# A change to a kernel

A Trainium2 kernel in raw Bass. Each change is traced through the code before it is run; then its result is given, and at the end why.

## The inputs

From the reference program:

~~~python
kernel_name = 'mk_decoder_preln_d1_seqx_r4_5ef8a4'
~~~

The reference program's inputs, by name, type and shape:

~~~text
x: float32 [16, 256, 512]
ctx_2048: float32 [16, 256, 512]
L0_attn_wq: float32 [512, 512]
L0_attn_wk: float32 [32, 512]
L0_attn_wv: float32 [32, 512]
L0_attn_wo: float32 [512, 512]
L0_attn_k_compress_w: float32 [8, 32]
L0_attn_v_compress_w: float32 [8, 32]
L0_attn_k_decompress_w: float32 [32, 8]
L0_attn_v_decompress_w: float32 [32, 8]
L0_xattn_w: float32 [512]
L0_xattn_u: float32 [512]
L0_ffn_w_gate: float32 [2048, 512]
L0_ffn_w_up: float32 [2048, 512]
L0_ffn_w_down: float32 [512, 2048]
L0_ffn_ln_weight: float32 [2048]
~~~

## The kernel

This version passes the check below. Parts that the changes do not touch are left out, as marked.

~~~python
import numpy as np
import concourse.bass as bass
from concourse import mybir
from concourse.alu_op_type import AluOpType as ALU
fp32 = mybir.dt.float32
bf16 = mybir.dt.bfloat16
ACT = mybir.ActivationFunctionType
AX = mybir.AxisListType
B, S, D = 16, 256, 512
H, HD, MLA = 16, 32, 8
I = 2048
P = 128
NT = S // P
# ... lines 14 to 20 stand in the diff
NF = I // FN
MAGIC = 12582912.0
LN_EPS, RMS_EPS, QUANT_EPS, SUM_EPS = 1e-5, 1e-6, 1e-5, 1e-8
U_LOW, U_HIGH = -80.0, 64.0
class Event:
    def __init__(self, nc, name, per=1, unit=1):
        self.sem, self.per, self.unit = nc.alloc_semaphore(name), per, unit
    def at(self, b, k=None):
        return self.unit * (self.per * b + (self.per if k is None else k + 1))
def build(nc, a, out, k_scratch, v_scratch):
    def sb(name, shape, dt=fp32):
        return nc.alloc_sbuf_tensor(name, shape, dt)
    ident = sb("ident", [P, P])
    ident_bf = sb("ident_bf", [P, P], bf16)
    blend = sb("blend", [P, OUTS])
# ... lines 36 to 53 left out
    w_mean = sb("w_mean", [P, 3])
    w_scale = sb("w_scale", [P, 3])
    ext = sb("ext", [P, 2, 2, 2 * B])
    ext1 = sb("ext1", [P, 4])
    ext_all = sb("ext_all", [P, 4])
    grid = sb("grid", [P, 3, 2])
# ... lines 60 to 76 stand in the diff
    rows = sb("rows", [P, 3, NT, D])
    x_rows = [rows[:, k] for k in range(3)]
    sums = sb("sums", [P, 6 * NC * S])
    GG = sums[:, 0:2 * NC * S].rearrange("p (c n s) -> p c n s", c=NC, n=2)
    state = sums[:, 2 * NC * S:2 * NC * S + 2 * NC * (S + 1)].rearrange("p (c n s) -> p c n s", c=NC, n=2)
    DEN, NUM = 0, 1
    at_soft = 2 * NC * S + 2 * NC * (S + 1)
    soft = sums[:, at_soft:at_soft + NC * OUTS].rearrange("p (c q) -> p c q", c=NC)
    amax = sb("amax", [P, 2, NT])
    q_tok = sb("q_tok", [P, NT, D], bf16)
    qT = sb("qT", [P, NC, S], bf16)
# ... lines 88 to 98 left out
    col = [{n: fs[:, t, NF + k:NF + k + 1] for k, n in enumerate(col_names)} for t in range(NT)]
    x_in = [rows[:, 0:2], wide[:, 1:3, :].rearrange("p u (t d) -> p u t d", t=NT)]
    xT_in = [sums[:, k * 2 * NC * S:(k + 1) * 2 * NC * S].rearrange("p (u c s) -> p u c s", u=2, c=NC)
             for k in range(3)]
    cursor = [0]
    def small(rows, n):
        at = cursor[0]
        cursor[0] += n
        return arena[0:rows, at:at + n]
# ... lines 108 to 121 stand in the diff
                w_down[:, :, :].rearrange("p (k c) n -> p k (c n)", k=NC)]
    GATE, UP, DOWN = 0, 1, 2
    def w_chunk(m, k):
        return work[:, k * I:(k + 1) * I]
    stats = {n: (sb(f"stats_{n}", [P, k, 6]), sb(f"mv_{n}", [P, k, 2]), sb(f"rstd_{n}", [P, k]))
             for n, k in (("x", 2 * NT), ("att", NT), ("wkv", NT))}
    bank = [nc.alloc_psum_tensor(f"bank{k}", [P, 512], fp32) for k in range(8)]
    bank_bf = [bank[k][:, :].bitcast(bf16) for k in range(8)]
    def in_bank(k, c):
        return bank[k][:, :].rearrange("p (c s) -> p c s", c=c)
    sc = {n: wkv_s[:, k, :] for k, n in enumerate(("grow", "decay", "u", "bonus", "shift"))}
    PAIRS = B // 2
    TOK_BANK = (1, 7)
    def event(name, per=1, unit=1):
        return Event(nc, name, per, unit)
    first_loads, large_loads = event("first_loads", 6, 16), event("large_loads", 2, 16)
    const_loads = event("const_loads", 5, 16)
    x_loaded = [[event(f"x_loaded{k}{u}", unit=16) for u in both] for k in both]
    x_in_loaded = [event(f"x_in_loaded{k}", 2, 16) for k in range(3)]
    trig_stored = [event(f"trig_stored{k}", unit=16) for k in both]
# ... lines 142 to 151 stand in the diff
        event(n) for n in ("wkv_mean", "wkv_centred", "wq_mean", "wq_centred")]
    wq_loaded = event("wq_loaded", unit=16)
    key_kv, key_roped, grow_made, grow_kept = [event(n) for n in ("key_kv", "key_roped", "grow_made", "grow_kept")]
    key_grown, key_raw, key_ext = event("key_grown", 2), event("key_raw", 2), event("key_ext", 2)
    w_summed, w_round, w_bound, w_tern = [
        [event(f"{n}{m}", NC) for m in range(3)] for n in ("w_summed", "w_round", "w_bound", "w_tern")]
    w_col, w_all, w_mean_set, w_scale_set = [
        [event(f"{n}{m}") for m in range(3)] for n in ("w_col", "w_all", "w_mean_set", "w_scale_set")]
    wkv_const, wkv_tabs = event("wkv_const", 5), event("wkv_tabs", 2)
# ... lines 161 to 168 stand in the diff
    normed, wo_made = event("normed", 3 * NC), event("wo_made", NT)
    x1_set, x1_bn, x1_mv, x1_var, x1_rstd, x1_norm = [
        event(n, k) for n, k in (("x1_set", NT), ("x1_bn", NT), ("x1_mv", NT), ("x1_var", 1), ("x1_rstd", 1),
                                 ("x1_norm", NT))]
    key_T, exp_set, value_set = event("key_T"), event("exp_set", NC), event("value_set")
    den_first, first_set, state_set, joined = event("den_first"), event("first_set"), event("state_set", 2 * NC), event("joined", NC)
    den_logged, den_inverted, refined, y_part, y_set = [
        event(n, 2) for n in ("den_logged", "den_inverted", "refined", "y_part", "y_set")]
    y_T, x2_set, x2_bn, x2_mv, x2_var, x2_rstd = [
        event(n, k) for n, k in (("y_T", NT), ("x2_set", NT), ("x2_bn", NT), ("x2_mv", NT), ("x2_var", 1),
                                 ("x2_rstd", 1))]
    f_norm, f_peak, f_deq, f_scale, f_square, f_scaled, f_quant = [
        event(n, k) for n, k in (("f_norm", NT), ("f_peak", 3), ("f_deq", 2), ("f_scale", 1), ("f_square", 2),
                                 ("f_scaled", NT), ("f_quant", NT))]
# ... lines 183 to 189 left out
    hid_turned = [[event(f"hid_turned{t}{k}", unit=16) for k in both] for t in range(NT)]
    def sq_before(t, n):
        return (0, NF * t + n - 2) if n >= 2 else (1 - t, NF * (1 - t) + n + 2)
    def sync_program(sy):
        def load_x(j, u):
            if j >= 2:
                sy.wait_ge(key_bn.sem, key_bn.at(j - 2))
            sy.dma_start(x_in[j % 2][:, u], a["x"][2 * j + u].rearrange("(t p) d -> p t d", p=P)).then_inc(
                x_loaded[j % 2][u].sem, 16)
        def load_columns(j, u):
            if j >= 3:
                sy.wait_ge(key_kv.sem, key_kv.at(j - 3))
            sy.dma_start(xT_in[j % 3][:, u], a["xT"][2 * j + u].rearrange("(c p) s -> p c s", p=P)).then_inc(
# ... lines 203 to 209 stand in the diff
                sy.wait_ge(w_tern[m - 1].sem, w_tern[m - 1].at(0, k))
            dst = w_chunk(m, k)
            sy.dma_start(dst.rearrange("p (c n) -> p c n", n=D) if m == DOWN else dst, mats[m][k]).then_inc(
                w_loaded[m][k].sem, 16)
        def load_residual(b):
            if b == 0:
                sy.wait_ge(key_bn.sem, key_bn.at(PAIRS - 2))
            if b >= 3:
                for t in range(NT):
                    sy.wait_ge(out_stored[t].sem, out_stored[t].at(b - 3))
# ... lines 220 to 226 stand in the diff
                sy.wait_ge(k_set.sem, k_set.at(b - 1))
                sy.wait_ge(v_set.sem, v_set.at(b - 1))
                sy.wait_ge(roped.sem, roped.at(b - 1))
# ... lines 230 to 244 stand in the diff
                sy.wait_ge(up_made.sem, up_made.at(w - 1))
            for t in range(NT):
                sy.dma_start(qT[:, :, t * P:(t + 1) * P], q_tok[:, t, :], transpose=True).then_inc(tok_T.sem, 16)
        def turn_hidden(f, t, k):
            sy.wait_ge(h_quant.sem, h_quant.at(f, t))
            if f:
                sy.wait_ge(down_made.sem, down_made.at(f - 1, t))
            half = slice(k * NI // 2, (k + 1) * NI // 2)
            sy.dma_start(hid_T[:, t, half, :], hid_q[:, t, k * I // 2:(k + 1) * I // 2], transpose=True).then_inc(
                hid_turned[t][k].sem, 16)
        def store(f, t):
            sy.wait_ge(out_set.sem, out_set.at(f, t))
            sy.dma_start(out[f].rearrange("(t p) d -> t p d", p=P)[t], x_rows[f % 3][:, t, :]).then_inc(out_stored[t].sem, 16)
        def next_queries(b):
            if b + 1 < B:
                load_queries(b + 1)
        def next_keys(b):
            if b + 1 < B:
                load_keys(b + 1)
        def next_residual(b):
            if b + 1 < B:
                load_residual(b + 1)
        def next_values(b):
            if b + 1 < B:
                load_values(b + 1)
        for j in range(PAIRS):
            for u in both:
# ... lines 272 to 275 left out
            if j == 3:
                sy.dma_start(wq_sb[:, :, :], a["wqT"].rearrange("(c p) n -> p c n", p=P)).then_inc(wq_loaded.sem, 16)
        load_queries(0)
        load_keys(0)
        load_residual(0)
        for j in (PAIRS - 2, PAIRS - 1):
            store_trig(j)
        for k in range(NC):
            load_weights(GATE, k)
        load_values(0)
        for k in range(NC):
            load_weights(UP, k)
        for i in range(B + 2):
# ... lines 289 to 294 stand in the diff
                turn_hidden(f, 0, 1)
                turn_hidden(f, 1, 0)
                turn_hidden(f, 1, 1)
                store(f, 0)
                store(f, 1)
            if i == 0:
                load_weights(DOWN, 0)
                load_weights(DOWN, 1)
                load_weights(DOWN, 2)
                load_weights(DOWN, 3)
            if do_wkv:
                turn_tokens(w)
            if do_att:
                next_keys(b)
                next_residual(b)
                next_values(b)
        for t in range(NT):
            sy.wait_ge(out_stored[t].sem, out_stored[t].at(B - 1))
    def tensor_program(te):
        def keys_project(j):
            te.wait_ge(x_in_loaded[j % 3].sem, x_in_loaded[j % 3].at(j // 3))
            if j == 0:
                te.wait_ge(wkv_centred.sem, wkv_centred.at(0))
            if j >= 2:
                te.wait_ge(key_roped.sem, key_roped.at(j - 2))
            for c in range(NC):
                last = te.matmul(in_bank(4 + j % 2, 2)[0:3 * HD], wkv_sb[:, c, :], xT_in[j % 3][:, :, c, :],
                                 start=c == 0, stop=c == NC - 1)
            last.then_inc(key_kv.sem, 1)
        def keys_spread(j):
# ... lines 325 to 328 left out
            for n in range(2 * NT):
                last = te.transpose(bank[2 + j % 2][0:3 * HD, n * P:(n + 1) * P],
                                    rs[:, n:n + 1].to_broadcast([P, 3 * HD]), ident[:, :])
            last.then_inc(key_spread.sem, 1)
        def keys_grow(j):
            roped = roped_kv[j % 2]
# ... lines 335 to 343 stand in the diff
                    at = n * 2 * HD
                    last = te.matmul(bank[TOK_BANK[j % 2]][:, at:at + 2 * HD].rearrange("p (g e) -> p g e", g=2),
                                     roped[:, u, t * P:(t + 1) * P], by, start=n == 0, stop=True,
                                     skip_group_check=True)
            last.then_inc(key_grown.sem, 1)
        def column_means(dst, weights, made):
            for c in range(NC):
                last = te.matmul(dst, ones_mean, weights[:, c, :], start=c == 0, stop=c == NC - 1)
            last.then_inc(made.sem, 1)
# ... lines 353 to 360 stand in the diff
                keys_project(j)
                keys_spread(j)
            if j == 1:
                te.wait_ge(grow_kept.sem, grow_kept.at(0))
            if j:
                keys_grow(j - 1)
            if j == PAIRS - 2:
                te.wait_ge(wq_loaded.sem, wq_loaded.at(0))
                column_means(bank[0][:, :], wq_sb, wq_mean)
        def queries(b, k):
            te.wait_ge(xT_loaded.sem, xT_loaded.at(b))
            if b == 0:
                te.wait_ge(wq_centred.sem, wq_centred.at(0))
                te.wait_ge(key_raw.sem, key_raw.at(PAIRS - 2))
            if b:
                te.wait_ge(x1_set.sem, x1_set.at(b - 1, k))
            for n in (2 * k, 2 * k + 1):
                for c in range(NC):
                    last = te.matmul(in_bank(k, 2)[:, n % 2, :], wq_sb[:, c, n * P:(n + 1) * P], xT[:, c, :],
                                     start=c == 0, stop=c == NC - 1)
            last.then_inc(q_made.sem, 1)
        def scores(b, c):
            if c == 0:
                if b:
                    te.wait_ge(exp_set.sem, exp_set.at(b - 1))
# ... lines 386 to 418 stand in the diff
                te.wait_ge(large_loads.sem, large_loads.at(0))
            for c in range(NC):
                last = te.matmul(bank[t][:, :], heads_T[:, c, t * P:(t + 1) * P], wo_sb[:, c, :],
                                 start=c == 0, stop=c == NC - 1)
            last.then_inc(wo_made.sem, 1)
        def wkv_keys(b):
            if b:
                te.wait_ge(x2_set.sem, x2_set.at(b - 1))
            for t in range(NT):
                te.wait_ge(x1_key.sem, x1_key.at(b, t))
                for c in range(NC):
                    last = te.transpose(in_bank(2 + c // 2, 2)[:, c % 2, t * P:(t + 1) * P],
                                        tok[:, t, c * P:(c + 1) * P], ident[:, :])
            last.then_inc(key_T.sem, 1)
        def wkv_back(w, t):
            te.wait_ge(y_set.sem, y_set.at(w))
            if w + 1 < B:
                te.wait_ge(normed.sem, normed.at(w + 1, 3 * (3 - t) + 1))
            for c in range(NC):
                last = te.transpose(in_bank(3 - t, NC)[:, c, :], GG[:, c, NUM, t * P:(t + 1) * P], ident[:, :])
            last.then_inc(y_T.sem, 1)
        def gate_up(f, t, n):
            cols = slice(n * FN, (n + 1) * FN)
            for m, made in ((0, gate_made), (1, up_made)):
                k = 2 * (NF * t + n) + m
                if k == 0:
                    if f == 0:
                        te.wait_ge(w_tern[UP].sem, w_tern[UP].at(0))
# ... lines 447 to 455 left out
                for c in range(NC):
                    last = te.matmul(bank[4 + k % 4][:, :], qT[:, c, t * P:(t + 1) * P], w_up_gate[:, m, c, cols],
                                     start=c == 0, stop=c == NC - 1)
                last.then_inc(made.sem, 1)
        def down(f, t, k):
# ... lines 461 to 464 left out
            for c in range(k * NI // 2, (k + 1) * NI // 2):
                last = te.matmul(bank[6 + t][:, :], hid_T[:, t, c, :], w_down[:, c, :],
                                 start=c == 0, stop=c == NI - 1)
            if k:
                last.then_inc(down_made.sem, 1)
        te.wait_ge(const_loads.sem, const_loads.at(0))
        te.wait_ge(win_set.sem, win_set.at(0))
        for i in range(B + 2):
            b, w, f = i, i - 1, i - 2
            do_att, do_wkv, do_ffn = b < B, 0 <= w < B, f >= 0
# ... lines 475 to 519 left out
    def scalar_program(se):
        se.dma_start(wkv_sb, a["wkvT"].rearrange("(c p) n -> p c n", p=P)).then_inc(first_loads.sem, 16)
        for dst, src in ((squeeze_T, "squeeze_T"), (grow_k, "grow_k"), (grow_v, "grow_v"), (ident[:, :], "ident"),
                         (rope_kv, "rope_kv")):
            se.dma_start(dst, a[src]).then_inc(first_loads.sem, 16)
        def keep_raw(j):
            if j >= 2:
# ... lines 527 to 535 stand in the diff
            se.copy(raw[j % 2], grown).then_inc(key_raw.sem, 1)
            se.wait_ge(key_raw.sem, key_raw.at(j))
            se.dma_start(v_scratch[2 * j:2 * j + 2].rearrange("u p n -> p u n"), v_raw[j % 2]).then_inc(
                kv_stored[j % 2].sem, 16)
        def sum_weights(m, k):
            before = (m, k - 1) if k else (m - 1, NC - 1) if m else None
# ... lines 542 to 551 left out
            keep_raw(j)
            if j == 1:
                wkv_tables()
        def set_keys(b):
            se.wait_ge(kv_grid.sem, kv_grid.at(b))
            if b == 0:
# ... lines 558 to 570 stand in the diff
                    se.wait_ge(num_made.sem, num_made.at(b - 1))
                elif c == 0 and j == 0:
                    for k in both:
# ... lines 574 to 580 stand in the diff
                se.wait_ge(normed.sem, normed.at(b - 1, 3 * c + 2))
            se.wait_ge(den_made.sem, den_made.at(b, c))
            se.activation(soft[:, c, :], bank[c][:, 0:OUTS], ACT.Ln, bias=sum_eps[:, :]).then_inc(
                logged.sem, 1)
        def inverses(b, c):
            se.wait_ge(logged.sem, logged.at(b, c))
            se.activation(soft[:, c, :], soft[:, c, :], ACT.Exp, scale=-1.0).then_inc(inverted.sem, 1)
        def wkv_logs(w, k):
            cs = slice(2 * k, 2 * k + 2)
            se.wait_ge(joined.sem, joined.at(w))
            se.activation(state[:, cs, DEN, 1:], GG[:, cs, DEN, :], ACT.Ln).then_inc(den_logged.sem, 1)
        def wkv_inverses(w, k):
            cs = slice(2 * k, 2 * k + 2)
            se.wait_ge(den_logged.sem, den_logged.at(w, k))
            se.activation(state[:, cs, DEN, 1:], state[:, cs, DEN, 1:], ACT.Exp, scale=-1.0).then_inc(
                den_inverted.sem, 1)
        def scale_tokens(w):
            se.wait_ge(f_norm.sem, f_norm.at(w))
            se.wait_ge(f_scale.sem, f_scale.at(w))
            for t in range(NT):
                se.activation(tok_f[:, t, :], tok_f[:, t, :], ACT.Copy, scale=amax[:, 1, t:t + 1]).then_inc(
                    f_scaled.sem, 1)
        def scale_hidden(f, t):
            se.wait_ge(z_set.sem, z_set.at(f, NF * t + NF - 1))
            se.wait_ge(h_scale.sem, h_scale.at(f, 4 * t + 3))
            se.activation(hid_w[:, t, :], hid_w[:, t, :], ACT.Copy, scale=col[t]["qscale"]).then_inc(h_scaled.sem, 1)
        def exps(b):
# ... lines 608 to 610 left out
            for c in range(NC):
                se.activation(GG[:, c, DEN, :], in_bank(2 + c // 2, 2)[:, c % 2, :], ACT.Exp,
                              bias=sc["shift"][:, c:c + 1]).then_inc(exp_set.sem, 1)
        def silu(f, t, n):
# ... lines 615 to 619 left out
            se.activation(gated[:, n % 2, :], bank[4 + 2 * (n % 2)][:, :], ACT.Silu,
                          scale=deq[:, 0, t:t + 1]).then_inc(silu_set.sem, 1)
# ... lines 622 to 625 left out
        for i in range(B + 2):
            b, w, f = i, i - 1, i - 2
            do_att, do_wkv, do_ffn = b < B, 0 <= w < B, f >= 0
# ... lines 629 to 681 left out
            if i == 0:
                sum_weights(UP, 0)
                sum_weights(UP, 1)
                sum_weights(UP, 2)
                sum_weights(UP, 3)
# ... lines 687 to 690 left out
    def vector_program(ve):
        ve.memset(minus_half[:, :], -0.5).then_inc(eps_set.sem, 1)
        ve.memset(rms_eps[:, :], RMS_EPS).then_inc(eps_set.sem, 1)
        ve.memset(sum_eps[:, :], SUM_EPS).then_inc(eps_set.sem, 1)
        ve.memset(ln_eps[:, :], LN_EPS).then_inc(eps_set.sem, 1)
        ve.memset(ones_mean, 1.0 / D).then_inc(eps_set.sem, 1)
        def keys_stats(j):
# ... lines 698 to 700 left out
            for u in both:
# ... lines 702 to 707 left out
            ve.memset(spare[:, :], 0.0)
            for n in range(2 * NT):
                ve.bn_aggr(mv[:, n, :], st[:, n, :]).then_inc(key_mv.sem, 1)
        def keys_centre():
            ve.wait_ge(wkv_mean.sem, wkv_mean.at(0))
# ... lines 713 to 719 stand in the diff
                             op=ALU.subtract).then_inc(wq_centred.sem, 1)
        def keys_rope(j):
            ve.wait_ge(key_spread.sem, key_spread.at(j))
            if j >= 2:
                ve.wait_ge(trig_stored[j % 2].sem, trig_stored[j % 2].at(j // 2 - 1))
            ve.tensor_tensor(rope_rows[j % 2], in_bank(2 + j % 2, 2)[0:3 * HD],
                             rope_kv.unsqueeze(1).to_broadcast([3 * HD, 2, S]), op=ALU.mult).then_inc(
# ... lines 727 to 731 left out
            ve.tensor_tensor(roped_kv[j % 2], in_bank(4 + j % 2, 2)[0:3 * HD], rope_rows[j % 2], op=ALU.mult).then_inc(
                key_roped.sem, 1)
        def keys_ext(j):
            ve.wait_ge(key_raw.sem, key_raw.at(j))
# ... lines 736 to 738 left out
        def round_weights(m, k):
            ve.wait_ge(w_scale_set[m].sem, w_scale_set[m].at(0))
            ve.wait_ge(w_summed[m].sem, w_summed[m].at(0))
            ve.tensor_scalar(w_chunk(m, k), w_chunk(m, k), w_scale[:, m:m + 1], MAGIC, ALU.mult, ALU.add).then_inc(
# ... lines 743 to 749 left out
        def wkv_constants():
# ... lines 751 to 755 left out
            ve.tensor_tensor(sc["u"], u_, sc["grow"], op=ALU.add).then_inc(wkv_const.sem, 1)
            ve.wait_ge(wkv_const.sem, wkv_const.at(0, 2))
            ve.tensor_scalar(sc["u"], sc["u"], U_HIGH, U_LOW, ALU.min, ALU.max).then_inc(wkv_const.sem, 1)
            ve.wait_ge(wkv_const.sem, wkv_const.at(0, 3))
            ve.tensor_scalar(sc["shift"], sc["u"], -1.0, 0.0, ALU.mult, ALU.min).then_inc(wkv_const.sem, 1)
# ... lines 761 to 771 stand in the diff
            ve.wait_ge(w_summed[m].sem, w_summed[m].at(0))
            ve.tensor_reduce(abs_sum[:, m:m + 1], abs_sums[:, m, :], AX.X, ALU.add).then_inc(w_col[m].sem, 1)
            ve.wait_ge(w_all[m].sem, w_all[m].at(0))
            ve.tensor_scalar(w_mean[:, m:m + 1], abs_tot[:, m:m + 1], 1.0 / (I * D), QUANT_EPS, ALU.mult,
                             ALU.max).then_inc(w_mean_set[m].sem, 1)
            ve.wait_ge(w_mean_set[m].sem, w_mean_set[m].at(0))
            ve.reciprocal(w_scale[:, m:m + 1], w_mean[:, m:m + 1]).then_inc(w_scale_set[m].sem, 1)
        def set_grid():
# ... lines 780 to 783 left out
            ve.tensor_tensor(grid[:, 0, :], both_ext[:, 0, :], both_ext[:, 1, :], op=ALU.add).then_inc(
                grid_set.sem, 1)
            ve.wait_ge(grid_set.sem, grid_set.at(0, 0))
            ve.tensor_scalar(grid[:, 0, :], grid[:, 0, :], 1.0 / 255.0, None, ALU.mult).then_inc(grid_set.sem, 1)
            ve.tensor_scalar(grid[:, 2, :], both_ext[:, 1, :], -1.0, None, ALU.mult).then_inc(grid_set.sem, 1)
            ve.wait_ge(grid_set.sem, grid_set.at(0, 2))
            ve.reciprocal(grid[:, 1, :], grid[:, 0, :]).then_inc(grid_set.sem, 1)
# ... lines 791 to 810 left out
                ve.bn_aggr(mv[:, t, :], st[:, t, :]).then_inc(mv_done.sem, 1)
        def normalise(name, src, dst, done):
            st, mv, rs = stats[name]
            for t in range(NT):
                ve.tensor_scalar(dst[:, t, :], src[:, t, :], mv[:, t, 0:1], rs[:, t:t + 1],
# ... lines 816 to 826 stand in the diff
        def rope(b, k):
            if b:
                ve.wait_ge(key_T.sem, key_T.at(b - 1))
            ve.wait_ge(kv_loaded.sem, kv_loaded.at(b))
            ve.wait_ge(q_made.sem, q_made.at(b, k))
# ... lines 832 to 837 stand in the diff
            ve.wait_ge(num_made.sem, num_made.at(b, c))
            ve.wait_ge(weighted.sem, weighted.at(b, c))
            ve.tensor_tensor(heads_T[:, c, 0:BLK], num[:, 0:BLK], r[:, 0:BLK], op=ALU.mult).then_inc(normed.sem, 1)
            ve.tensor_tensor(r[:, BLK:], num[:, BLK:OUTS], r[:, BLK:], op=ALU.mult).then_inc(normed.sem, 1)
            ve.wait_ge(normed.sem, normed.at(b, 3 * c + 1))
            ve.tensor_tensor(heads_T[:, c, BLK:S].rearrange("p (n q) -> p n q", q=BLK), two[:, :, 0, :],
                             two[:, :, 1, :], op=ALU.add).then_inc(normed.sem, 1)
        def residual(b):
            ve.wait_ge(res_loaded[b % 2].sem, res_loaded[b % 2].at(b // 2))
            for t in range(NT):
                ve.wait_ge(wo_made.sem, wo_made.at(b, t))
                ve.tensor_tensor(x_rows[b % 3][:, t, :], bank[t][:, :], x_rows[b % 3][:, t, :], op=ALU.add).then_inc(x1_set.sem, 1)
# ... lines 850 to 860 left out
        def scan(w, n):
# ... lines 862 to 865 left out
            for c in range(NC):
                ve.tensor_tensor_scan(state[:, c, n, 1:S + 1], sc["decay"][:, c:c + 1].to_broadcast([P, S]),
                                      GG[:, c, n, :], 0.0, ALU.mult, ALU.add).then_inc(state_set.sem, 1)
        def join(w):
            ve.wait_ge(first_set.sem, first_set.at(w))
            ve.wait_ge(den_first.sem, den_first.at(0))
            for c in range(NC):
                ve.wait_ge(state_set.sem, state_set.at(w, NC + c))
                ve.scalar_tensor_tensor(GG[:, c], GG[:, c], sc["bonus"][:, c:c + 1], state[:, c, :, 0:S],
                                        op0=ALU.mult, op1=ALU.add).then_inc(joined.sem, 1)
        def refine(w, k):
            cs = slice(2 * k, 2 * k + 2)
# ... lines 878 to 880 left out
        def quotient(w, k):
            cs = slice(2 * k, 2 * k + 2)
# ... lines 883 to 886 left out
        def wkv_residual(w, t):
            ve.wait_ge(y_T.sem, y_T.at(w, t))
            ve.wait_ge(x1_set.sem, x1_set.at(w))
            ve.tensor_tensor(x_rows[w % 3][:, t, :], x_rows[w % 3][:, t, :], bank[3 - t][:, :], op=ALU.subtract).then_inc(
# ... lines 891 to 896 left out
        def wkv_quantise(w):
            am, inv = amax[:, 0, :], amax[:, 1, :]
            if w + 1 < B:
                ve.wait_ge(scored.sem, scored.at(w + 1))
# ... lines 901 to 920 left out
        def wkv_round(w):
# ... lines 922 to 924 left out
            for t in range(NT):
                ve.tensor_scalar(q_tok[:, t, :], tok_f[:, t, :], MAGIC, MAGIC, ALU.add, ALU.subtract).then_inc(
                    f_quant.sem, 1)
        def hidden(f, t, n):
# ... lines 929 to 935 left out
            ve.tensor_tensor(hid[:, n % 2, :], bank[4 + k % 4][:, :], gated[:, n % 2, :], op=ALU.mult).then_inc(
                hid_set.sem, 1)
        def peak(f, t):
# ... lines 939 to 941 left out
            ve.tensor_reduce(col[t]["ms"], fs[:, t, 0:NF], AX.X, ALU.add).then_inc(sq_sum.sem, 1)
# ... lines 943 to 956 left out
        def hidden_round(f, t):
            ve.wait_ge(h_scaled.sem, h_scaled.at(f, t))
            if f:
                for k in both:
                    ve.wait_ge(hid_turned[t][k].sem, hid_turned[t][k].at(f - 1))
            ve.tensor_scalar(hid_q[:, t, :], hid_w[:, t, :], MAGIC, MAGIC, ALU.add, ALU.subtract).then_inc(
                h_quant.sem, 1)
        def output(f, t):
            ve.wait_ge(down_made.sem, down_made.at(f, t))
            ve.scalar_tensor_tensor(x_rows[f % 3][:, t, :], bank[6 + t][:, :], col[t]["deq"], x_rows[f % 3][:, t, :],
                                    op0=ALU.mult, op1=ALU.add).then_inc(out_set.sem, 1)
        ve.wait_ge(grid_set.sem, grid_set.at(0))
        ve.memset(state[:, :, DEN, 0:1], 1.0).then_inc(den_first.sem, 1)
        ve.wait_ge(wkv_tabs.sem, wkv_tabs.at(0))
        for i in range(B + 2):
            b, w, f = i, i - 1, i - 2
            do_att, do_wkv, do_ffn = b < B, 0 <= w < B, f >= 0
            if do_att:
# ... lines 975 to 980 stand in the diff
                round_weights(GATE, 1)
                round_weights(GATE, 2)
                round_weights(GATE, 3)
            if do_wkv:
                values(w)
# ... lines 986 to 1009 left out
            if i == 0:
                weight_mean(UP)
                round_weights(UP, 0)
                round_weights(UP, 1)
                round_weights(UP, 2)
                round_weights(UP, 3)
# ... lines 1016 to 1035 left out
    def pool_program(ge):
        for dst, src in ((ident_bf, "ident_bf"), (blend, "blend"), (wu, "wu")):
            ge.dma_start(dst.ap(), a[src]).then_inc(const_loads.sem, 16)
        ge.dma_start(w_row, a["w_row"].to_broadcast([P, D])).then_inc(const_loads.sem, 16)
        ge.dma_start(steps_t[:, :], a["steps_t"]).then_inc(const_loads.sem, 16)
        ge.wait_ge(eps_set.sem, eps_set.at(0))
        def row_rstd(name, b, mv_done, var, rstd):
# ... lines 1043 to 1045 left out
            ge.tensor_tensor(rs[:, :], mv[:, :, 1], ln_eps[:, 0:n], op=ALU.add).then_inc(var.sem, 1)
            ge.wait_ge(var.sem, var.at(b))
            ge.tensor_tensor(rs[:, :], rs[:, :], minus_half[:, 0:n], op=ALU.pow).then_inc(rstd.sem, 1)
        def weight_total(m):
            ge.wait_ge(w_col[m].sem, w_col[m].at(0))
            ge.partition_all_reduce(abs_tot[:, m:m + 1], abs_sum[:, m:m + 1], P, bass.bass_isa.ReduceOp.add).then_inc(
# ... lines 1052 to 1073 left out
        def weigh_hidden(f, t, n):
            cols = slice(n * FN, (n + 1) * FN)
# ... lines 1076 to 1082 left out
        def hidden_rstd(f, t):
# ... lines 1084 to 1088 left out
            ge.tensor_tensor(c["ms"], c["ms"], rms_eps[:, :], op=ALU.add).then_inc(ms_set.sem, 1)
# ... lines 1090 to 1095 left out
        def outputs(w, k):
            cs = slice(2 * k, 2 * k + 2)
# ... lines 1098 to 1104 left out
        for i in range(B + 2):
            b, w, f = i, i - 1, i - 2
            do_att, do_wkv, do_ffn = b < B, 0 <= w < B, f >= 0
# ... lines 1108 to 1123 left out
            if i == 0:
                weight_total(UP)
# ... lines 1126 to 1142 left out
def tables():
    inv_freq = (1.0 / 10000.0 ** (np.arange(0, HD, 2, dtype=np.float32) / HD)).astype(np.float32)
    freqs = np.outer(np.arange(S, dtype=np.float32), inv_freq).astype(np.float32)
    emb = np.concatenate([freqs, freqs], -1)
    cos, sin = np.cos(emb), np.sin(emb)
    signed = np.concatenate([-sin[:, :HD // 2], sin[:, HD // 2:]], -1)
    alpha = np.linspace(0.0, 1.0, BLK, dtype=np.float32)
    blend = np.concatenate([np.ones(BLK, np.float32)] + 3 * [1 - alpha, alpha])
    t = np.arange(S, dtype=np.float32)
    return {
        "ident": np.eye(P, dtype=np.float32),
        "ident_bf": np.eye(P).astype(mybir.dt.np(bf16)),
        "rope_kv": np.concatenate([cos.T, -signed.T, np.ones((HD, S), np.float32)]),
        "blend": blend[None].repeat(P, 0),
        "steps_t": t.reshape(NT, P).T,
    }
def kernel(**inputs):
    import concourse.bacc as bacc
    from concourse.bass_utils import run_bass_kernel_spmd
    g = {k: np.asarray(v) for k, v in inputs.items()}
    wk, kc, vc = g["L0_attn_wk"], g["L0_attn_k_compress_w"], g["L0_attn_v_compress_w"]
    kd, vd = g["L0_attn_k_decompress_w"], g["L0_attn_v_decompress_w"]
    half = HD // 2
    squeeze = np.zeros((3 * HD, 2 * MLA), np.float32)
# ... lines 1167 to 1175 stand in the diff
        "x": g["x"], "xT": g["x"].transpose(0, 2, 1), "ctxT": g["ctx_2048"].transpose(0, 2, 1),
        "wqT": g["L0_attn_wq"].T, "woT": g["L0_attn_wo"].T,
        "wkvT": np.concatenate([wk, wk, g["L0_attn_wv"]]).T,
        "squeeze_T": squeeze.T, "grow_k": grow_k, "grow_v": grow_v,
        "wu": np.stack([g["L0_xattn_w"].reshape(NC, P).T, g["L0_xattn_u"].reshape(NC, P).T], 1),
        "w_row": g["L0_xattn_w"].reshape(1, D),
        "wgT": g["L0_ffn_w_gate"].T, "wuT": g["L0_ffn_w_up"].T, "wdT": g["L0_ffn_w_down"].T,
        "lnw": g["L0_ffn_ln_weight"].reshape(1, I),
    }
    arrays = {f"in_{k}": np.ascontiguousarray(v) for k, v in arrays.items()}
    nc = bacc.Bacc("TRN2", target_bir_lowering=False, num_devices=1)
# ... lines 1187 to 1193 stand in the diff
    return r.results[0]["out"]
~~~

## The check

Each version is built for the chip and then run in the instruction-level simulator with its race detector on. The run must end, and the outputs must be finite and agree with the reference within bounds. A version can fail by a data race, a semaphore race, a deadlock, NaN or inf, wrong values, a read of memory that it has not written, or a refusal by the build. The simulator fills memory that was never written with NaN and refuses most reads of bytes that still belong to an earlier tile. The race detector takes semaphore waits and drains, with what follows from them, as order. Queue order serves between TensorE's matmuls and transposes, except in the row-tile case below; on another engine it does not order a compute instruction's write after an earlier compute instruction's read, whatever the distance. It also counts as data races, when nothing orders them, two engines on one PSUM bank and 32-partition quadrant, reads included; two matmuls from different row tiles of one tiling mode into one bank and quadrant; and two Pool instructions in which different Q7 cores both read or both write the same 16 partitions, the cores being counted from each operand's start partition. A wait on an engine's compute instruction covers its earlier compute instructions. Most reads of SBUF or PSUM bytes last written under another tensor's name are refused, padding included.

## Change 1, to the kernel above

~~~diff
--- before.py
+++ after.py
@@ -14,7 +14,7 @@
 NC = D // P
 NI = I // P
 BLK = 64
-QW = 3 * BLK
+NW = S // BLK - 1
 QUAD = P // HD
 OUTS = 7 * BLK
 FN = 512
@@ -60,17 +60,19 @@
     wide = sb("wide", [P, 3, NC * S])
     xT, q_cos, q_sin = [wide[:, k, :].rearrange("p (c s) -> p c s", c=NC) for k in range(3)]
     heads_T = q_cos
+    q_swap = xT
     ctx_T = sb("ctx_T", [P, NC, S])
-    kv_b = sb("kv_b", [P, NT * HD + 4 * S])
-    v_q = kv_b[:, 0:NT * HD].rearrange("p (t e) -> p t e", t=NT)
-    KEYS = slice(NT * HD, NT * HD + 2 * S)
-    cos_q, sin_q = [kv_b[:, NT * HD + n * S:NT * HD + (n + 1) * S] for n in (2, 3)]
-    LO, ALL, HI = 0, 1, 2
-    v_win = sb("v_win", [P, NT, 3, HD])
-    k_pair = sb("k_pair", [P, 2, S])
-    one_win = sb("one_win", [P, 3, HD])
-    arena = sb("arena", [P, NT * H * QW])
-    prob = arena[:, :].rearrange("p (k h q) -> p k h q", k=NT, h=H)
+    VALUES, KEYS = slice(0, NW * HD), slice(NW * HD, NW * HD + S)
+    kv_b = sb("kv_b", [P, NW * HD + 3 * S])
+    v_q = kv_b[:, VALUES].rearrange("p (t e) -> p t e", t=NW)
+    cos_q, sin_q = [kv_b[:, NW * HD + n * S:NW * HD + (n + 1) * S] for n in (1, 2)]
+    LAST = NW
+    v_win = sb("v_win", [P, NW + 1, HD])
+    k_win = sb("k_win", [P, S])
+    ALL, HI = 0, 1
+    one_win = sb("one_win", [P, 2, HD])
+    arena = sb("arena", [P, NW * H * P])
+    prob = arena[:, :].rearrange("p (k h q) -> p k h q", k=NW, h=H)
     tok = wide[:, 1, :].rearrange("p (t d) -> p t d", t=NT)
     tok_f = wide[:, 2, :].rearrange("p (t d) -> p t d", t=NT)
     both = (0, 1)
@@ -108,14 +110,14 @@
     w_row = small(P, D)
     roped_kv = [small(3 * HD, 2 * S).rearrange("p (u s) -> p u s", u=2) for k in both]
     rope_rows = [small(3 * HD, 2 * S).rearrange("p (u s) -> p u s", u=2) for k in both]
-    k_raw = [small(2 * HD, 2 * S).rearrange("p (u n) -> p u n", u=2) for k in both]
+    k_raw = [small(HD, 2 * S).rearrange("p (u n) -> p u n", u=2) for k in both]
     raw = [small(P, 2 * 2 * NT * HD).rearrange("p (g n e) -> p g n e", g=2, n=2 * NT) for k in both]
     v_raw = [raw[k][:, 1].rearrange("p (u t) e -> p u (t e)", u=2) for k in both]
     wkv_sb = small(P, NC * 3 * HD).rearrange("p (c n) -> p c n", c=NC)
     ones_mean = small(P, P)
     rope_kv = small(3 * HD, S)
-    grown_by = small(3 * HD, 3 * HD)
-    squeeze_T, grow_k, grow_v = small(2 * MLA, 3 * HD), small(2 * MLA, 2 * HD), small(2 * MLA, HD)
+    grown_by = small(3 * HD, 2 * HD)
+    squeeze_T, grow_k, grow_v = small(2 * MLA, 3 * HD), small(2 * MLA, HD), small(2 * MLA, HD)
     mats = [a["wgT"].rearrange("(c p) n -> c p n", p=P), a["wuT"].rearrange("(c p) n -> c p n", p=P),
             a["wdT"].rearrange("(k c p) n -> k p c n", p=P, c=NI // NC)]
     tern_dst = [w_up_gate[:, 0, :, :], w_up_gate[:, 1, :, :],
@@ -142,10 +144,10 @@
     kv_stored = [event(f"kv_stored{k}", 2, 16) for k in both]
     w_loaded = [[event(f"w_loaded{m}{k}", unit=16) for k in range(NC)] for m in range(3)]
     xT_loaded, ctx_loaded = [event(n, unit=16) for n in ("xT_loaded", "ctx_loaded")]
-    kv_loaded = event("kv_loaded", QUAD + 1, 16)
+    kv_loaded = event("kv_loaded", QUAD + 3, 16)
     res_loaded = [event(f"res_loaded{k}", unit=16) for k in both]
     out_stored = [event(f"out_stored{t}", unit=16) for t in range(NT)]
-    eps_set, win_set = event("eps_set", 5), event("win_set", 5)
+    eps_set, win_set = event("eps_set", 5), event("win_set", 4)
     key_bn, key_mv = event("key_bn", 2 * NT), event("key_mv", 2 * NT)
     key_var, key_rstd, key_spread, key_rows = [event(n) for n in ("key_var", "key_rstd", "key_spread", "key_rows")]
     wkv_mean, wkv_centred, wq_mean, wq_centred = [
@@ -161,8 +163,9 @@
     grow_set = event("grow_set", NT)
     x1_key = event("x1_key", NT)
     ext_col, ext_everywhere, grid_set = event("ext_col"), event("ext_everywhere"), event("grid_set", 4)
-    q_made, roped = event("q_made", 2), event("roped", 4)
-    kv_grid, k_set, v_set = event("kv_grid", 4), event("k_set"), event("v_set", 3)
+    q_made, roped, rotated = event("q_made", 2), event("roped", 4), event("rotated", 2)
+    q_turned = [event(f"q_turned{k}", unit=16 * 2 * QUAD) for k in both]
+    kv_grid, k_set, v_set = event("kv_grid", 4), event("k_set"), event("v_set", 2)
     scored, prob_set = event("scored", H), event("prob_set", H)
     den_made, num_made, logged, inverted, weighted = [
         event(n, NC) for n in ("den_made", "num_made", "logged", "inverted", "weighted")]
@@ -203,7 +206,7 @@
                 x_in_loaded[j % 3].sem, 16)
         def store_trig(j):
             sy.wait_ge(key_rows.sem, key_rows.at(j))
-            sy.dma_start(k_scratch[2 * j:2 * j + 2, 2 * HD:].rearrange("u p n -> p u n"),
+            sy.dma_start(k_scratch[2 * j:2 * j + 2, HD:].rearrange("u p n -> p u n"),
                          rope_rows[j % 2][0:2 * HD]).then_inc(trig_stored[j % 2].sem, 16)
         def load_weights(m, k):
             if m:
@@ -220,7 +223,7 @@
             sy.dma_start(x_rows[b % 3], a["x"][b].rearrange("(t p) d -> p t d", p=P)).then_inc(res_loaded[b % 2].sem, 16)
         def load_queries(b):
             if b:
-                sy.wait_ge(q_made.sem, q_made.at(b - 1))
+                sy.wait_ge(rotated.sem, rotated.at(b - 1))
             sy.dma_start(xT, a["xT"][b].rearrange("(c p) s -> p c s", p=P)).then_inc(xT_loaded.sem, 16)
         def load_keys(b):
             if b:
@@ -230,15 +233,26 @@
             pair = b // 2
             sy.wait_ge(kv_stored[pair % 2].sem, kv_stored[pair % 2].at(pair // 2))
             sy.wait_ge(trig_stored[pair % 2].sem, trig_stored[pair % 2].at(pair // 2))
-            k_src = k_scratch[b].rearrange("(n e) s -> e n s", n=4)
+            k_src = k_scratch[b].rearrange("(n e) s -> e n s", n=3)
             for j in range(QUAD):
-                sy.dma_start(kv_b[j * HD:(j + 1) * HD, NT * HD:].rearrange("e (n s) -> e n s", n=4), k_src).then_inc(
+                sy.dma_start(kv_b[j * HD:(j + 1) * HD, NW * HD:].rearrange("e (n s) -> e n s", n=3), k_src).then_inc(
                     kv_loaded.sem, 16)
-            sy.dma_start(kv_b[:, 0:NT * HD], v_scratch[b]).then_inc(kv_loaded.sem, 16)
+            v_src = v_scratch[b].rearrange("p (t e) -> p t e", t=NT)
+            sy.dma_start(v_q[:, 0:NW:2, :], v_src).then_inc(kv_loaded.sem, 16)
+            sy.dma_start(v_q[0:BLK, 1, :], v_src[BLK:P, 0, :]).then_inc(kv_loaded.sem, 16)
+            sy.dma_start(v_q[BLK:P, 1, :], v_src[0:BLK, 1, :]).then_inc(kv_loaded.sem, 16)
         def load_values(b):
             if b:
                 sy.wait_ge(joined.sem, joined.at(b - 1))
             sy.dma_start(ctx_T[:, :, :], a["ctxT"][b].rearrange("(c p) s -> p c s", p=P)).then_inc(ctx_loaded.sem, 16)
+        def turn_queries(b, k):
+            sy.wait_ge(roped.sem, roped.at(b, 2 * k + 1))
+            sy.wait_ge(q_made.sem, q_made.at(b))
+            for j in range(QUAD):
+                lo, mid, hi = j * HD, j * HD + HD // 2, (j + 1) * HD
+                for to, src in ((slice(lo, mid), slice(mid, hi)), (slice(mid, hi), slice(lo, mid))):
+                    sy.dma_start(q_swap[to, 2 * k:2 * k + 2, :], q_sin[src, 2 * k:2 * k + 2, :]).then_inc(
+                        q_turned[k].sem, 16)
         def turn_tokens(w):
             sy.wait_ge(f_quant.sem, f_quant.at(w))
             if w:
@@ -289,6 +303,8 @@
             b, w, f = i, i - 1, i - 2
             do_att, do_wkv, do_ffn = b < B, 0 <= w < B, f >= 0
             if do_att:
+                turn_queries(b, 0)
+                turn_queries(b, 1)
                 next_queries(b)
             if do_ffn:
                 turn_hidden(f, 0, 0)
@@ -335,9 +351,9 @@
             te.wait_ge(key_roped.sem, key_roped.at(j))
             if j:
                 te.wait_ge(key_raw.sem, key_raw.at(j - 1))
-            te.matmul(bank[6][0:2 * HD, :], grown_by[:, 0:2 * HD], roped.rearrange("p u s -> p (u s)"), start=True,
+            te.matmul(bank[6][0:HD, :], grown_by[:, 0:HD], roped.rearrange("p u s -> p (u s)"), start=True,
                       stop=True).then_inc(key_grown.sem, 1)
-            by = grown_by.rearrange("p (g e) -> p g e", g=3)[:, 0:3:2, :]
+            by = grown_by.rearrange("p (g e) -> p g e", g=2)
             for u in both:
                 for t in range(NT):
                     n = u * NT + t
@@ -353,8 +369,8 @@
         te.wait_ge(eps_set.sem, eps_set.at(0))
         te.wait_ge(first_loads.sem, first_loads.at(0))
         column_means(bank[1][:, 0:3 * HD], wkv_sb, wkv_mean)
-        te.matmul(bank[0][0:3 * HD, 0:2 * HD], squeeze_T, grow_k, start=True, stop=True)
-        te.matmul(bank[0][0:3 * HD, 2 * HD:3 * HD], squeeze_T, grow_v, start=False, stop=True,
+        te.matmul(bank[0][0:3 * HD, 0:HD], squeeze_T, grow_k, start=True, stop=True)
+        te.matmul(bank[0][0:3 * HD, HD:2 * HD], squeeze_T, grow_v, start=False, stop=True,
                   skip_group_check=True).then_inc(grow_made.sem, 1)
         for j in range(PAIRS + 1):
             if j < PAIRS:
@@ -386,33 +402,34 @@
                 else:
                     te.wait_ge(key_rows.sem, key_rows.at(PAIRS - 1))
                 te.wait_ge(k_set.sem, k_set.at(b))
-                te.wait_ge(roped.sem, roped.at(b))
             else:
                 te.wait_ge(prob_set.sem, prob_set.at(b, QUAD * c - 1))
-            for kt in range(NT):
-                for n, q in enumerate((q_cos, q_sin)):
-                    for j in range(QUAD):
-                        head = slice(j * HD, (j + 1) * HD)
-                        last = te.matmul(bank[j][:, kt * QW:(kt + 1) * QW], k_pair[head, n, kt * P:(kt + 1) * P],
-                                         q[head, c, kt * BLK:kt * BLK + QW], start=n == 0, stop=n == 1,
-                                         skip_group_check=True)
-                        if kt == NT - 1 and n == 1:
-                            last.then_inc(scored.sem, 1)
-        sums_of = ((0, ALL, 0, 2, 0), (0, HI, 1, 2, 2), (1, LO, 0, 2, 2), (1, ALL, 1, 2, 4), (1, HI, 2, 1, 6))
+            if c % 2 == 0:
+                te.wait_ge(rotated.sem, rotated.at(b, c // 2))
+            for n in range(NW):
+                window = slice(n * BLK, n * BLK + P)
+                for j in range(QUAD):
+                    head = slice(j * HD, (j + 1) * HD)
+                    last = te.matmul(bank[j][:, n * P:(n + 1) * P], k_win[head, window], q_cos[head, c, window],
+                                     start=True, stop=True, skip_group_check=True)
+                    if n == NW - 1:
+                        last.then_inc(scored.sem, 1)
         def four_heads(b, c, k, by):
-            for n, (kt, part, q0, blocks, o0) in enumerate(sums_of):
+            for n in range(NW):
                 for j in range(QUAD):
-                    last = te.matmul(bank[k][j * HD:(j + 1) * HD, o0 * BLK:(o0 + blocks) * BLK], by(kt, part),
-                                     prob[:, kt, QUAD * c + j, q0 * BLK:(q0 + blocks) * BLK],
-                                     start=n == 0, stop=True, skip_group_check=True)
+                    te.matmul(bank[k][j * HD:(j + 1) * HD, n * P:(n + 1) * P], by(n), prob[:, n, QUAD * c + j, :],
+                              start=n == 0, stop=True, skip_group_check=True)
+            for j in range(QUAD):
+                last = te.matmul(bank[k][j * HD:(j + 1) * HD, NW * P:OUTS], by(LAST), prob[:, NW - 1, QUAD * c + j, BLK:],
+                                 start=False, stop=True, skip_group_check=True)
             return last
         def dens(b, c):
             te.wait_ge(prob_set.sem, prob_set.at(b, QUAD * (NC - 1) + c))
-            four_heads(b, c, c, lambda kt, part: one_win[:, part, :]).then_inc(den_made.sem, 1)
+            four_heads(b, c, c, lambda n: one_win[:, HI if n == LAST else ALL, :]).then_inc(den_made.sem, 1)
         def nums(b, c):
             te.wait_ge(v_set.sem, v_set.at(b))
             te.wait_ge(logged.sem, logged.at(b, c))
-            four_heads(b, c, c, lambda kt, part: v_win[:, kt, part, :]).then_inc(num_made.sem, 1)
+            four_heads(b, c, c, lambda n: v_win[:, n, :]).then_inc(num_made.sem, 1)
         def attention_out(b, t):
             te.wait_ge(normed.sem, normed.at(b))
             if b == 0:
@@ -527,9 +544,9 @@
                 se.wait_ge(kv_stored[j % 2].sem, kv_stored[j % 2].at(j // 2 - 1))
                 se.wait_ge(key_ext.sem, key_ext.at(j - 2))
             se.wait_ge(key_grown.sem, key_grown.at(j, 0))
-            se.copy(k_raw[j % 2], in_bank(6, 2)[0:2 * HD]).then_inc(key_raw.sem, 1)
+            se.copy(k_raw[j % 2], in_bank(6, 2)[0:HD]).then_inc(key_raw.sem, 1)
             se.wait_ge(key_raw.sem, key_raw.at(j, 0))
-            se.dma_start(k_scratch[2 * j:2 * j + 2, 0:2 * HD].rearrange("u p n -> p u n"), k_raw[j % 2]).then_inc(
+            se.dma_start(k_scratch[2 * j:2 * j + 2, 0:HD].rearrange("u p n -> p u n"), k_raw[j % 2]).then_inc(
                 kv_stored[j % 2].sem, 16)
             se.wait_ge(key_grown.sem, key_grown.at(j, 1))
             grown = bank[TOK_BANK[j % 2]][:, 0:4 * 2 * HD].rearrange("p (n g e) -> p g n e", n=4, g=2)
@@ -558,13 +575,14 @@
                 se.wait_ge(grid_set.sem, grid_set.at(0))
             if b:
                 se.wait_ge(num_made.sem, num_made.at(b - 1))
-            for part, lo, hi in ((LO, 0, BLK), (ALL, 0, P), (HI, BLK, P)):
-                se.activation(v_win[lo:hi, :, part, :], v_q[lo:hi, :, :], ACT.Identity,
-                              scale=grid[lo:hi, 0, 1:2], bias=grid[lo:hi, 2, 1:2]).then_inc(v_set.sem, 1)
+            se.activation(v_win[:, 0:NW, :], v_q, ACT.Identity, scale=grid[:, 0, 1:2], bias=grid[:, 2, 1:2]).then_inc(
+                v_set.sem, 1)
+            se.activation(v_win[BLK:P, LAST, :], v_q[BLK:P, NW - 1, :], ACT.Identity, scale=grid[BLK:P, 0, 1:2],
+                          bias=grid[BLK:P, 2, 1:2]).then_inc(v_set.sem, 1)
             if b:
                 se.wait_ge(scored.sem, scored.at(b - 1))
-            se.activation(k_pair[:, :, :], kv_b[:, KEYS].rearrange("p (n s) -> p n s", n=2), ACT.Identity,
-                          scale=grid[:, 0, 0:1], bias=grid[:, 2, 0:1]).then_inc(k_set.sem, 1)
+            se.activation(k_win[:, :], kv_b[:, KEYS], ACT.Identity, scale=grid[:, 0, 0:1], bias=grid[:, 2, 0:1]).then_inc(
+                k_set.sem, 1)
         def probs(b, c):
             for j in range(QUAD):
                 if b and c == 0 and j == 0:
@@ -574,7 +592,7 @@
                         se.wait_ge(trig_stored[k].sem, trig_stored[k].at(PAIRS // 2 - 1))
                         se.wait_ge(kv_stored[k].sem, kv_stored[k].at(PAIRS // 2 - 1))
                 se.wait_ge(scored.sem, scored.at(b, QUAD * c + j))
-                se.activation(prob[:, :, QUAD * c + j, :], bank[j][:, 0:2 * QW].rearrange("p (k q) -> p k q", k=NT),
+                se.activation(prob[:, :, QUAD * c + j, :], bank[j][:, 0:NW * P].rearrange("p (k q) -> p k q", k=NW),
                               ACT.Sigmoid, scale=float(1.0 / np.sqrt(HD))).then_inc(prob_set.sem, 1)
         def logs(b, c):
             if b:
@@ -713,7 +731,7 @@
             ve.tensor_tensor(wkv_sb, wkv_sb, bank[1][:, 0:3 * HD].unsqueeze(1).to_broadcast([P, NC, 3 * HD]),
                              op=ALU.subtract).then_inc(wkv_centred.sem, 1)
             ve.wait_ge(grow_made.sem, grow_made.at(0))
-            ve.tensor_copy(grown_by, bank[0][0:3 * HD, 0:3 * HD]).then_inc(grow_kept.sem, 1)
+            ve.tensor_copy(grown_by, bank[0][0:3 * HD, 0:2 * HD]).then_inc(grow_kept.sem, 1)
         def queries_centre():
             ve.wait_ge(wq_mean.sem, wq_mean.at(0))
             ve.tensor_tensor(wq_sb[:, :, :], wq_sb[:, :, :], bank[0][:, :].unsqueeze(1).to_broadcast([P, NC, D]),
@@ -761,11 +779,10 @@
             for t in range(NT):
                 ve.tensor_scalar(grow_tab[:, t, :], w_row, 0.0, steps_t[:, t:t + 1], ALU.max, ALU.mult).then_inc(
                     grow_set.sem, 1)
-            ve.memset(v_win[:, :, :, :], 0.0).then_inc(win_set.sem, 1)
+            ve.memset(v_win[:, :, :], 0.0).then_inc(win_set.sem, 1)
         def window_ones():
             ve.memset(one_win[:, :, :], 0.0).then_inc(win_set.sem, 1)
             ve.wait_ge(win_set.sem, win_set.at(0, 0))
-            ve.memset(one_win[0:BLK, LO, :], 1.0).then_inc(win_set.sem, 1)
             ve.memset(one_win[:, ALL, :], 1.0).then_inc(win_set.sem, 1)
             ve.memset(one_win[BLK:P, HI, :], 1.0).then_inc(win_set.sem, 1)
         def weight_mean(m):
@@ -816,11 +833,11 @@
                                  ALU.subtract, ALU.mult).then_inc(done.sem, 1)
         def keys_grid(b):
             ve.wait_ge(kv_loaded.sem, kv_loaded.at(b))
-            for n, x in ((0, kv_b[:, KEYS]), (1, kv_b[:, 0:NT * HD])):
+            for n, x in ((0, kv_b[:, KEYS]), (1, kv_b[:, VALUES])):
                 ve.tensor_scalar(x, x, grid[:, 2, n:n + 1], grid[:, 1, n:n + 1], ALU.subtract, ALU.mult).then_inc(
                     kv_grid.sem, 1)
             ve.wait_ge(kv_grid.sem, kv_grid.at(b, 1))
-            both_kv = kv_b[:, 0:NT * HD + 2 * S]
+            both_kv = kv_b[:, 0:NW * HD + S]
             ve.tensor_scalar(both_kv, both_kv, MAGIC, MAGIC + 255.0, ALU.add, ALU.min).then_inc(kv_grid.sem, 1)
             ve.wait_ge(kv_grid.sem, kv_grid.at(b, 2))
             ve.tensor_scalar(both_kv, both_kv, MAGIC, 0.0, ALU.subtract, ALU.max).then_inc(kv_grid.sem, 1)
@@ -832,6 +849,11 @@
             for dst, by in ((q_cos, cos_q), (q_sin, sin_q)):
                 ve.tensor_tensor(dst[:, 2 * k:2 * k + 2, :], in_bank(k, 2), by.unsqueeze(1).to_broadcast([P, 2, S]),
                                  op=ALU.mult).then_inc(roped.sem, 1)
+        def rotate(b, k):
+            ve.wait_ge(q_turned[k].sem, q_turned[k].at(b))
+            half = slice(2 * k, 2 * k + 2)
+            ve.tensor_tensor(q_cos[:, half, :], q_cos[:, half, :], q_swap[:, half, :], op=ALU.add).then_inc(
+                rotated.sem, 1)
         def blend_windows(b, c):
             num, r = bank[c], soft[:, c, :]
             two = r[:, BLK:].rearrange("p (n s q) -> p n s q", s=2, q=BLK)
@@ -975,6 +997,8 @@
                 keys_grid(b)
                 rope(b, 0)
                 rope(b, 1)
+                rotate(b, 0)
+                rotate(b, 1)
             if i == 0:
                 weight_mean(GATE)
                 round_weights(GATE, 0)
@@ -1167,9 +1191,9 @@
     squeeze[0:HD, 0:MLA] = kc.T
     squeeze[HD:2 * HD, 0:MLA] = np.concatenate([kc.T[half:], kc.T[:half]])
     squeeze[2 * HD:, MLA:] = vc.T
-    grow_k = np.zeros((2 * MLA, 2 * HD), np.float32)
+    grow_k = np.zeros((2 * MLA, HD), np.float32)
     grow_v = np.zeros((2 * MLA, HD), np.float32)
-    grow_k[0:MLA] = np.concatenate([kd, kd[half:], kd[:half]]).T
+    grow_k[0:MLA] = kd.T
     grow_v[MLA:, :] = vd.T
     arrays = {
         **tables(),
@@ -1187,7 +1211,7 @@
     a = {k[3:]: nc.dram_tensor(k, v.shape, mybir.dt.from_np(v.dtype), kind="ExternalInput").ap()
          for k, v in arrays.items()}
     out = nc.dram_tensor("out", (B, S, D), fp32, kind="ExternalOutput").ap()
-    k_scratch = nc.dram_tensor("k_raw", (B, 4 * HD, S), fp32).ap()
+    k_scratch = nc.dram_tensor("k_raw", (B, 3 * HD, S), fp32).ap()
     v_scratch = nc.dram_tensor("v_raw", (B, P, NT * HD), fp32).ap()
     build(nc, a, out, k_scratch, v_scratch)
     r = run_bass_kernel_spmd(nc, [arrays], core_ids=[0])
~~~

### Trace

1. Hunks in order.
   - Constants: `QW` goes, `NW = S // BLK - 1` = 3 comes.
   - Buffers: `q_swap = xT` (wide row 0). `kv_b` is [P, 864], `v_q` has 3 windows, `v_win` has 4 slots, and `k_win`, `one_win` and `arena`/`prob` are reshaped.
   - Arena: `k_raw`, `grown_by` and `grow_k` are narrower.
   - Events: `kv_loaded` per 7, `win_set` 4, new `rotated` per 2, `q_turned[k]` with unit 128, `v_set` 2.
   - Sync helpers: `store_trig` writes from row HD. `load_queries` waits on `rotated`. `load_keys` issues 4 + 3 DMAs. `turn_queries` is new.
   - Sync main loop: `turn_queries` twice before `next_queries`.
   - Tensor: `keys_grow`, the prelude matmuls, `scores` and `four_heads`.
   - Scalar: `k_raw` copy and store, `set_keys`, `probs`.
   - Vector: `grown_by` copy, memsets, `keys_grid`, `rotate`, and two `rotate` calls in the loop.
   - Host: `grow_k`. DRAM: `k_scratch` of 3*HD rows.

2. Sizes. Old `arena` is 2*16*192 = 6144 floats, new is 3*16*128 = 6144. `kv_b` shrinks from 1088 to 864 columns. `v_win` is 4*32 = 128 columns against 192. Space does not grow.

3. Are the key rows placed correctly? `k_scratch` holds k in rows 0:32 and the two trig blocks in 32:96. `"(n e) s -> e n s", n=3` puts them at n = 0, 1, 2. `kv_b` columns 96:352 are KEYS, 352:608 `cos_q`, 608:864 `sin_q`. These agree.

4. Are the value windows right? `v_q[:, 0:NW:2, :]` fills windows 0 and 2 with tokens 0..127 and 128..255. Window 1 takes `v_src[BLK:P, 0]` (64..127) on partitions 0:64 and `v_src[0:BLK, 1]` (128..191) on 64:128. `keys_grid` reads columns 0:352 after 7*16 = 112 increments, all written. `v_win[BLK:P, LAST]` takes tokens 192..255, and its lower half is zero from the memset.

5. Algebra of the swap. Formerly the second product was the sum over e of k[swap e]·(q·sin)[e]. Substituting e' = swap e gives k[e']·(q·sin)[swap e'], which is what `q_swap[to] <- q_sin[src]` holds with halves exchanged inside each 32-row head. `rotate` adds it to `q_cos`. The values agree.

6. Scores and sums. Window n writes `bank[j]` columns n*128 to n*128+127, 384 in all, within 512. Each is a single matmul with `start=True`; `first_mm` clears bits and not data, by the Trainium skill's "PSUM — Partial Sum Buffer", so earlier windows keep their data. In `four_heads`, n=0 starts, and n=1, 2 and LAST write disjoint columns whose bits are clear, so they overwrite. Output columns 0:128, 128:256, 256:384 and 384:448 match the old o0 = 0, 2, 4, 6 blocks.

7. Does dropping `roped.at(b)` from `scores` let bank 1 be overwritten while `rope(b, 1)` reads it? Vector issues `rope(b,0)`, `rope(b,1)`, `rotate(b,0)`. The wait on `rotated.at(b, 0)` covers earlier Vector instructions. At c=2 the wait is on `rotated.at(b, 1)`. This is ordered.

8. Are the swap DMAs ordered? `turn_queries` waits for `roped.at(b, 2*k+1)`, so both products exist, and for `q_made.at(b)`, so the matmuls have finished with xT. Eight DMAs add 128, the value `q_turned[k].at(0)` asks for. `load_queries(b+1)` waits `rotated.at(b)`, after both DMA writes and Vector reads of the row. The data accesses are ordered if the queues advance.

9. Do the queues advance on the first trip? Vector, i=0, runs in this order:
   - `keys_grid(0)`, `rope(0, 0)`, `rope(0, 1)`
   - `rotate(0, 0)`, beginning with `ve.wait_ge(q_turned[k].sem, q_turned[k].at(b))`, value 128
   - `rotate(0, 1)`
   - only then `if i == 0: weight_mean(GATE)` and `round_weights(GATE, 0)` to `round_weights(GATE, 3)`.
   
   The increments to `q_turned[0]` come only from `turn_queries(0, 0)` on the sync queue.

10. Where does sync stand then? Before its main loop it runs `load_weights(GATE, k)`, `load_values(0)`, then `for k in range(NC): load_weights(UP, k)`. For m=1 the printed lines are `if m:` and `sy.wait_ge(w_tern[m - 1].sem, w_tern[m - 1].at(0, k))`, so UP chunk 0 waits for `w_tern[0]` to reach 1. `turn_queries` stands inside `for i in range(B + 2)`, behind all four of these waits.

11. Can `w_tern[GATE]` rise without Vector passing `rotate(0, 0)`? The lines incrementing it are left out. The ternary GATE weights come from the rounded chunk, and `round_weights` opens with `ve.wait_ge(w_scale_set[m].sem, ...)`. `w_scale_set[0]` is incremented by `ve.reciprocal` in `weight_mean(GATE)`, and this call also stands after `rotate(0, 1)`. The same sync wait protects `work` chunk k, which `round_weights` rewrites in place, from the UP load. So the increment must follow instructions behind the rotate.

12. The cycle: sync waits on `w_tern[0]` before loading UP 0; that needs Vector's `weight_mean(GATE)` and rounding; Vector is held at `q_turned[0] >= 128`; that needs sync's `turn_queries(0, 0)`. Did the old order have it? The old Vector went from `rope(0, 1)`, whose inputs come from `load_queries(0)` and `load_keys(0)` issued before the weight loads, straight to `weight_mean(GATE)`. It did not.

13. Could another queue issue the swap? `turn_queries` uses `sy.dma_start` throughout, and no printed line on another engine touches `q_turned`. For later trips, sync has earlier work behind it and Vector has `rope(b)` first, so the wait would be satisfiable; only the first trip closes the cycle.

14. Weighing. Layout, algebra, bank use and the reuse of xT hold on the printed lines. The sync/Vector cycle in trip 0 depends on no timing and is met before any output. The forecast is a deadlock, with Vector at `rotate(0, 0)` and sync at the UP load of chunk 0.

Verdict before the run: it deadlocks (chance of passing: 3 in 100).

### Result

The version deadlocked.

~~~text
DeadlockException: Deadlock detected!
simulate(): machine quiescent with 66 timeline(s) still parked — deadlock:
  core 0 I-1260: parked on SemWait { wait: SyncWait { sync_type: semaphore, id: 186, ant_name: Some("rotated"), wait_mode: sem_ge_imm, wait_value: Some(1), wait_reg: None }, receive_overhead_ns: 29 }
  core 0 I-13052: parked on SemWait { wait: SyncWait { sync_type: semaphore, id: 165, ant_name: Some("w_col0"), wait_mode: sem_ge_imm, wait_value: Some(1), wait_reg: None }, receive_overhead_ns: 35 }
[cut]
~~~

## Trying a fix

Steps 9 to 12 found the first cycle: `scores(0, 0)` parks at `rotated` 1, Pool's `weight_total(GATE)` at `w_col0` 1. A second waits behind it: sync's `next_values(b)` needs `joined.at(b)`, which Vector makes after `rotate(b + 1, ...)`. The swaps must precede both sync waits.

~~~diff
--- before.py
+++ after.py
@@ -298,4 +298,6 @@
             load_weights(GATE, k)
         load_values(0)
+        turn_queries(0, 0)
+        turn_queries(0, 1)
         for k in range(NC):
             load_weights(UP, k)
@@ -304,6 +306,4 @@
             do_att, do_wkv, do_ffn = b < B, 0 <= w < B, f >= 0
             if do_att:
-                turn_queries(b, 0)
-                turn_queries(b, 1)
                 next_queries(b)
             if do_ffn:
@@ -324,4 +324,7 @@
                 next_keys(b)
                 next_residual(b)
+                if b + 1 < B:
+                    turn_queries(b + 1, 0)
+                    turn_queries(b + 1, 1)
                 next_values(b)
         for t in range(NT):
~~~

Vector reaches `rope(0, 1)` before `weight_mean(GATE)` and `rope(b + 1, 1)` before `join(b)`, so the swap's own waits need nothing from the sync work now behind it. Its inputs are issued earlier by `load_queries` and `load_keys`. Each `q_turned[k]` still gains 128 per batch. The remaining risk is a left-out line, or a race or wrong value in the new windows that the deadlock hid; the printed waits and bank columns speak against it. Chance of passing: 85 in 100.

The patched version passed the check.

The pass confirms the three hunks together, in the simulator and not on a chip. No run tested the third hunk alone, and the failing run never reached the cycle that it removes. That cycle, and the forecast's order of `rope(b + 1, 1)` before `join(b)`, rest on a `join` call in left-out lines. The patch cures the fault and keeps the whole change. On sync, the waits now directly behind the swaps already needed Vector work that follows the `rope` calls the swaps wait for, so the new order adds no dependency that those loads did not already have.

## Why change 1 failed

The rule comes from the code: a wait holds its in-order queue, so an increment that stands behind it on that queue cannot satisfy it, directly or through another engine. Before the change Vector went from `rope` to its next work without waiting for any new sync DMA, which protected both the UP loads and the value loads. A chip would hang too: the Trainium skill's "Debugging Trainium Hangs" lists unsatisfiable semaphore waits as a cause.

The trace in hindsight. The forecast of a deadlock was right, and steps 9 to 12 decided it.

Step 13 is false where it says "only the first trip closes the cycle". Sync's `next_values(0)` stands before `turn_queries(1, 0)`, and the work it waits for comes after `rotate(1, 0)` on Vector. The failing run does not reach this cycle; the patched version puts both turns of the next batch before `next_values(b)`. The same step says that no printed line on another engine touches `q_turned`. Vector's `rotate` waits on it; what holds is that no printed line on another engine raises it.

Step 11 rested on left-out lines for the `w_tern` increment, and its inference fits the message. The exact place of the `join` call is also left out, but it belongs to the `do_wkv` work, which is printed as starting behind the `do_att` block. The layout, swap algebra and PSUM doubts of steps 3 to 8 are settled for the check by the patched version, which keeps those lines.

To carry over. When a change adds a two-way handoff between an in-order DMA queue and an engine, list every wait already ahead of the new DMAs on that queue, in the first trip and in the step from one trip to the next. Check that none needs work the engine issues behind its new wait.
